# A change to a kernel

A Trainium2 kernel in raw Bass. Each change is traced through the code before it is run; then its result is given, and at the end why.

## The inputs

The reference program's inputs, by name, type and shape:

~~~text
L0_attn_x: float32 [4, 512, 128]
L0_attn_mask: int32 [4, 128]
L0_attn_Wq: float32 [128, 128]
L0_attn_bq: float32 [128]
L0_attn_Wk: float32 [128, 128]
L0_attn_bk: float32 [128]
L0_attn_Wv: float32 [128, 128]
L0_attn_bv: float32 [128]
L0_attn_Wo: float32 [128, 128]
L0_attn_bo: float32 [128]
L0_attn_embK: float32 [129, 8]
L0_attn_embV: float32 [129, 8]
L0_ffn_w_gate: float32 [352, 128]
L0_ffn_w_up: float32 [352, 128]
L0_ffn_w_down: float32 [128, 352]
~~~

## The kernel

This version passes the check below. Parts that the changes do not touch are left out, as marked.

~~~python
from contextlib import ExitStack
import concourse.bass as bass
from concourse import mybir
F32 = mybir.dt.float32
BF16 = mybir.dt.bfloat16
U32 = mybir.dt.uint32
ALU = mybir.AluOpType
ACT = mybir.ActivationFunctionType
AX = mybir.AxisListType
B, S, H = 4, 512, 128
NH, DK = 16, 8
MRP = 64
VOCAB = 2 * MRP + 1
F = 352
BLK = 16
P = 128
QT = S // P
UNITS = B * QT
HEADS = UNITS * NH
GRP = 4
GROUPS = HEADS // GRP
PAIRS = [(0, 0), (0, 1), (1, 0), (1, 1), (0, 2), (2, 0)]
ROWS = len(PAIRS) * DK
KCOLS = S + 3 * P
QKCOLS = S + KCOLS
HALF = 2 * P
WIN = 2 * P
AHEAD = 3
LRING = 4
PRING = 2 * NH
BRING = 4
DRING = 2
XT = 3 * P - 1
FCH = [(0, P), (P, P), (2 * P, F - 2 * P)]
LN_EPS = 1e-5
TINY = 1e-12
BELOW_ONE = 1.0 - 2.0 ** -24
ROUND = 0.75 * 2.0 ** 23
EXPONENT = 0x7F800000
BIG = 3.0e38
LAG_EXP, LAG_T, LAG_EV, LAG_PV = 1, 3, 4, 8
UNIT_JOBS = {"xq": 7, "gate": 8, "up": 10, "ht": 21, "down": 22, "pvt": 28, "at": 41, "wo": 47}
BATCH_JOBS = {"xn": 1, "q": 2, "k": 14, "v": 17}
RELV, RELV_SLOTS = 20, 12
RELV_STEPS = 16
W_SLOT = 3
TAIL = 52
SLOTS = HEADS - NH + TAIL
def due(n, offset):
    u, o = divmod(n - offset, NH)
    return u if o == 0 and 0 <= u < UNITS else None
def due_batch(n, offset):
    b, o = divmod(n - offset, QT * NH)
    return b + 1 if o == 0 and 0 <= b < B - 1 else None
def plan_jobs():
    jobs = [("wqk", -1), ("xn", 0), ("q", 0), ("k", 0), ("v", 0)]
    for n in range(SLOTS):
        if 0 <= n - W_SLOT < 3:
            jobs.append(("wffn", n - W_SLOT))
        jobs += [(name, due(n, at)) for name, at in UNIT_JOBS.items() if due(n, at) is not None]
        jobs += [(name, due_batch(n, at)) for name, at in BATCH_JOBS.items() if due_batch(n, at) is not None]
    return {job: i for i, job in enumerate(jobs)}
def build(nc, x, Wq, bq, Wk, bk, Wv, bv, Wo, bo, embK, embV, w_gate, w_up, w_down, out):
    JOB = plan_jobs()
    x_u = x.rearrange("b (t p) h -> (b t) p h", p=P)
    out_u = out.rearrange("b (t p) h -> (b t) p h", p=P)
    with ExitStack() as ctx:
        def sb(name, shape, dt=F32):
            return ctx.enter_context(nc.sbuf_tensor(name, shape, dt))
        def bank(name):
            return ctx.enter_context(nc.psum_tensor(name, [P, 512], F32))
        def sem(name):
            return ctx.enter_context(nc.semaphore(name))
        d_parts = nc.dram_tensor("d_parts", (2, 3, P, QKCOLS), BF16).ap()
        d_skew = nc.dram_tensor("d_skew", (BRING, GRP, P, WIN), F32).ap()
        d_embv = nc.dram_tensor("d_embv", (XT, DK), F32).ap()
        d_ends = nc.dram_tensor("d_ends", (2, NH, DK), F32).ap()
        d_table = nc.dram_tensor("d_table", (len(PAIRS), DK, P), BF16).ap()
# ... lines 79 to 93 left out
        xn = sb("xn", [P, UNITS, P])
        xnT = sb("xnT", [P, S + MRP])
        qk32 = sb("qk32", [P, QKCOLS])
        qk_parts = sb("qk_parts", [P, 3, QKCOLS], BF16)
# ... lines 98 to 111 left out
        xq = sb("xq", [P, P])
# ... lines 113 to 117 left out
        ffn_e = sb("ffn_e", [P, P])
        ffn_f = sb("ffn_f", [P, P])
        ffn_gate = sb("ffn_gate", [P, 2, P])
        pv_sb = sb("pv_sb", [P, 512])
# ... lines 122 to 129 left out
        WC = 6 * P + F
# ... lines 131 to 135 left out
        WB = WC // BLK
        at = 3 * WC + 4 * P
# ... lines 138 to 141 left out
        at = 4 * WC + UNITS * P + 6 * UNITS
# ... lines 143 to 146 left out
        at = at + 6 * P
        et_parts = spare[0:DK, at:at + 3 * P].bitcast(BF16).rearrange("d (a r) -> d a r", a=len(PAIRS))
        at = at + 3 * P
# ... lines 150 to 155 left out
        p_pv = bank("p_pv")
        p_rv = bank("p_rv")
        p_m = bank("p_m")
        s_x = [sem(f"x_loaded{i}") for i in range(2)]
# ... lines 160 to 172 left out
        s_pq = [sem(f"q_parts_written{i}") for i in range(2)]
        s_pk = [sem(f"k_parts_written{i}") for i in range(2)]
# ... lines 175 to 195 left out
        v_rt = sem("relative_value_tables_ready")
        a_xnT = sem("xnT_ready")
        a_qk = sem("qk32_ready")
        a_cast = sem("parts_cast")
        vg_sub = sem("parts_subtracted")
        v_vv = sem("values_ready")
        t_r = sem("rel_products_done")
# ... lines 203 to 210 left out
        t_pv = sem("pv_group_done")
        t_rv = sem("rel_values_done")
        m_full = sem("job_written")
        m_free = sem("job_read")
        v_q = [sem("quant_x_vector_steps"), sem("quant_h_vector_steps")]
        g_q = [sem("quant_x_pool_steps"), sem("quant_h_pool_steps")]
        g_f = sem("silu_pool_steps")
        v_f = sem("silu_reciprocals")
        a_pv = sem("pv_copied")
        v_rel = sem("rel_values_transposed")
        g_att = sem("attention_steps")
        g_end = sem("end_steps")
        quant = [(xq[:, :], xqT[:, :], xq[:, :], P), (t_a[:, :], t_b[:, :], hq[:, :], F)]
        def job_full(eng, name, i):
            eng.wait_ge(m_full, JOB[(name, i)] + 1)
        def job_free(eng, name, i):
            if JOB[(name, i)]:
                eng.wait_ge(m_free, JOB[(name, i)])
        def window_pieces(qt):
            if qt == 0:
                return [(P, None, 320), (0, P, P), (448, MRP, MRP)]
            if qt == QT - 1:
                return [(0, None, 256), (448, None, 64), (256, 0, 192)]
            if qt == 1:
                return [(256, None, 256), (0, 0, 256)]
            return [(0, None, 2), (128, 0, 256)]
        pieces = [len(window_pieces(qt)) for qt in range(QT)]
        def acc_before(n):
            u, h = divmod(n, NH)
            return sum(pieces[v % QT] for v in range(u)) * NH + h * pieces[u % QT]
        def rel_needs(eng, n_group):
            hb = n_group * GRP // (2 * NH)
            eng.wait_ge(s_ql[hb % 2], 16 * 12 * (hb // 2 + 1))
        block = ctx.enter_context(nc.Block())
        @block.sync
        def _(sp):
# ... lines 247 to 271 left out
            def zero_background(i):
                sp.dma_start(d_skew[i].rearrange("g p c -> p g c"),
                             zeros[:, :].unsqueeze(1).to_broadcast([P, GRP, WIN])).then_inc(s_z, 16)
            zero_background(0)
            sp.wait_ge(v_et, 9)
            sp.dma_start(d_table.rearrange("a d r -> d a r"), et_parts[:, :, :]).then_inc(s_etw, 16)
            def write_q_parts(b):
                sp.wait_ge(vg_sub, 4 * b + 2)
                sp.wait_ge(a_cast, 4 * b + 2)
                if b >= 2:
                    sp.wait_ge(s_ql[0], 16 * 12 * (b - 1))
                    sp.wait_ge(s_ql[1], 16 * 12 * (b - 1))
                sp.dma_start(d_parts[b % 2].rearrange("a p c -> p a c")[:, :, 0:S],
                             qk_parts[:, :, 0:S]).then_inc(s_pq[b % 2], 16)
            def write_k_parts(b):
                sp.wait_ge(vg_sub, 4 * b + 4)
                sp.wait_ge(a_cast, 4 * b + 4)
                if b >= 2:
                    sp.wait_ge(s_kl[b % 2], 16 * 12 * (b // 2))
                sp.dma_start(d_parts[b % 2].rearrange("a p c -> p a c")[:, :, S:QKCOLS],
                             qk_parts[:, :, S:QKCOLS]).then_inc(s_pk[b % 2], 16)
            def load_k(b, i):
                if i == 0:
                    sp.wait_ge(s_pk[b % 2], 16 * (b // 2 + 1))
                    if b >= 2:
                        sp.wait_ge(t_s, NH * QT * (b - 1))
                e, g = divmod(i, len(PAIRS))
                r0, a = e * ROWS + g * DK, PAIRS[g][1]
                src = d_parts[b % 2, a].rearrange("(m e d) c -> e d m c", e=2, d=DK)[e, :, :, S:QKCOLS]
                sp.dma_start(k_st[r0:r0 + DK, b % 2, :, :], src).then_inc(s_kl[b % 2], 16)
            def load_q(hb, i):
                b = hb // 2
                if i == 0:
                    sp.wait_ge(s_pq[b % 2], 16 * (b // 2 + 1))
                    sp.wait_ge(g_qz, 1 if hb == 0 else 2)
                    if hb >= 2:
                        sp.wait_ge(t_s, 2 * NH * (hb - 1))
                e, g = divmod(i, len(PAIRS))
                r0, a = e * ROWS + g * DK, PAIRS[g][0]
                c0 = HALF * (hb % 2)
                src = d_parts[b % 2, a].rearrange("(m e d) c -> e d m c", e=2, d=DK)[e, :, :, c0:c0 + HALF]
                sp.dma_start(q_st[r0:r0 + DK, hb % 2, e::2, :], src).then_inc(s_ql[hb % 2], 16)
            def write_d(g):
                sp.wait_ge(g_d, 2 * (g + 1))
                if g < BRING:
                    sp.wait_ge(s_z, 16 * (g + 1))
                if g >= BRING:
                    sp.wait_ge(s_br[g % BRING], 16 * (g // BRING))
                dst = bass.AP(d_skew.tensor, d_skew.offset + (g % BRING) * GRP * P * WIN,
                              [[WIN + 1, P], [P * WIN, GRP], [1, P]])
                sp.dma_start(dst, d_rows[:, g % DRING, :, :]).then_inc(s_dw[g % BRING], 16)
            def load_window(g):
                sp.wait_ge(s_dw[g % BRING], 16 * (g // BRING + 1))
                if g >= BRING:
                    sp.wait_ge(v_l, GRP * (g - BRING + 1))
                sp.dma_start(win[:, g % BRING, :, :], d_skew[g % BRING].rearrange("g p c -> p g c"))\
                  .then_inc(s_br[g % BRING], 16)
# ... lines 329 to 380 left out
        def _(pool):
# ... lines 382 to 400 left out
            def finish_weights():
                pool.wait_ge(v_w, 7)
                pool.tensor_tensor(w_t, w_t, w_m, ALU.subtract).then_inc(g_w, 1)
                pool.wait_ge(g_w, 1)
                pool.tensor_tensor(w_t.rearrange("p (b k) -> p b k", k=BLK), w_t.rearrange("p (b k) -> p b k", k=BLK),
                                   w_scale.unsqueeze(2).to_broadcast([P, WB, BLK]), ALU.mult).then_inc(g_w, 1)
            def split_first(b, step, lo, hi):
                pool.wait_ge(a_cast, 4 * b + step + 1)
                pool.tensor_tensor(qk32[:, lo:hi], qk32[:, lo:hi], qk_parts[:, 0, lo:hi], ALU.subtract).then_inc(vg_sub, 1)
            def split_second(b, step, lo, hi):
                pool.wait_ge(vg_sub, 4 * b + step + 1)
                pool.wait_ge(a_cast, 4 * b + step + 2)
                pool.tensor_tensor(qk_parts[:, 2, lo:hi], qk32[:, lo:hi], qk_parts[:, 1, lo:hi], ALU.subtract)\
                    .then_inc(vg_sub, 1)
            def quant_t(kind, u, src):
                t, _, _, width = quant[kind]
                nb = width // BLK
                pool.wait_ge(v_q[kind], 6 * u + 3)
                if u:
                    pool.wait_ge(g_q[kind], 3 * u)
                    if kind == 0:
                        pool.wait_ge(m_full, JOB[("xq", u - 1)] + 1)
                pool.tensor_tensor(t.rearrange("p (b k) -> p b k", k=BLK), src.rearrange("p (b k) -> p b k", k=BLK),
                                   qrecip[:, kind, 0:nb].unsqueeze(2).to_broadcast([P, nb, BLK]), ALU.mult)\
                    .then_inc(g_q[kind], 1)
            def finish_quant(kind, u):
                t, m, dst, width = quant[kind]
                nb = width // BLK
                pool.wait_ge(v_q[kind], 6 * (u + 1))
                if u and kind == 1:
                    pool.wait_ge(m_full, JOB[("ht", u - 1)] + 1)
                pool.tensor_tensor(t, t, m, ALU.subtract).then_inc(g_q[kind], 1)
                pool.wait_ge(g_q[kind], 3 * u + 2)
                pool.tensor_tensor(dst.rearrange("p (b k) -> p b k", k=BLK), t.rearrange("p (b k) -> p b k", k=BLK),
                                   qscale[:, kind, 0:nb].unsqueeze(2).to_broadcast([P, nb, BLK]), ALU.mult)\
                    .then_inc(g_q[kind], 1)
            def d_rows_of(g):
                pool.wait_ge(a_r, g + 1)
                if g:
                    pool.wait_ge(g_d, 2 * g)
                rows = d_rows[:, g % DRING, :, :]
                pool.tensor_tensor(steps[:, :, :], band[:, :].unsqueeze(1).to_broadcast([P, GRP, P]),
                                   rows[:, :, 0:1].to_broadcast([P, GRP, P]), ALU.mult).then_inc(g_d, 1)
                pool.wait_ge(g_d, 2 * g + 1)
                pool.tensor_tensor(rows, rows, steps[:, :, :], ALU.add).then_inc(g_d, 1)
# ... lines 446 to 449 left out
            for n in range(SLOTS):
# ... lines 451 to 457 left out
                    finish_quant(0, u)
                u = due(n, 13)
                if u is not None:
                    pool.wait_ge(v_f, 6 * u + 4)
                    pool.wait_ge(m_free, JOB[("up", u)] + 1)
                    pool.tensor_tensor(f_g[:, :], f_g[:, :], f_e[:, :], ALU.mult).then_inc(g_f, 1)
                u = due(n, 16)
                if u is not None:
                    quant_t(1, u, f_g[:, :])
                u = due(n, 19)
                if u is not None:
                    finish_quant(1, u)
                u = due(n, 25)
                if u is not None:
                    pool.wait_ge(v_f, 6 * u + 6)
                    if u >= 2:
                        pool.wait_ge(g_end, 2 * (u - 1))
                    pool.tensor_tensor(ffn_gate[:, u % 2, :], ffn_f[:, :], ffn_e[:, :], ALU.mult).then_inc(g_f, 1)
                v = due(n, 38)
                if v is not None:
                    pool.wait_ge(v_rel, v + 1)
                    if v == 0:
                        pool.wait_ge(v_const, 3)
                    pool.wait_ge(m_free, JOB[("pvt", v)] + 1)
                    own = own_row[:, :].unsqueeze(1).unsqueeze(3).to_broadcast([P, NH, GRP, DK])
                    pool.tensor_tensor(relT[:, :, :, :], relT[:, :, :, :], own, ALU.mult).then_inc(g_att, 1)
                    for i in range(GRP):
                        pool.wait_ge(g_att, 6 * v + 1 + i)
                        pool.tensor_tensor(pv_q[:, :, :], pv_q[:, :, :], relT[:, :, i, :], ALU.add).then_inc(g_att, 1)
                    pool.wait_ge(g_att, 6 * v + 5)
                    if v:
                        pool.wait_ge(m_full, JOB[("at", v - 1)] + 1)
                    pool.tensor_tensor(att[:, :].rearrange("p (h d) -> p h d", d=DK), pv_q[:, :, :],
                                       rinv[:, :].unsqueeze(2).to_broadcast([P, NH, DK]), ALU.mult).then_inc(g_att, 1)
                v = due(n, 49)
                if v is not None:
                    y = y_end[:, v % 2, :]
                    pool.wait_ge(m_free, JOB[("wo", v)] + 1)
                    pool.wait_ge(g_f, 2 * (v + 1))
                    pool.tensor_tensor(y, y, ffn_gate[:, v % 2, :], ALU.mult).then_inc(g_end, 1)
                    pool.wait_ge(g_end, 2 * v + 1)
                    pool.wait_ge(s_xe, 16 * (v + 1))
                    pool.tensor_tensor(y, y, x_end[:, :], ALU.add).then_inc(g_end, 1)
                b = due_batch(n, BATCH_JOBS["q"] + 1)
                if b:
                    split_first(b, 0, 0, S)
                b = due_batch(n, BATCH_JOBS["q"] + 7)
                if b:
                    split_second(b, 0, 0, S)
                b = due_batch(n, BATCH_JOBS["k"] + 9)
                if b:
                    split_first(b, 2, S, QKCOLS)
                b = due_batch(n, BATCH_JOBS["k"] + 13)
                if b:
                    split_second(b, 2, S, QKCOLS)
        @block.scalar
        def _(act):
            act.wait_ge(v_ln, 2)
            act.wait_ge(v_const, 2)
            act.activation(rstd[:, 0, 0:QT], mv[:, 0:QT, 1], ACT.Sqrt, bias=eps[:, 0:1]).then_inc(a_ln, 1)
            job_full(act, "wqk", -1)
            act.activation(wT[:, :, :].rearrange("p a b -> p (a b)"), p_m[:, :], ACT.Copy).then_inc(m_free, 1)
            def copy_xnT(b):
                if b:
                    act.wait_ge(m_full, JOB[("v", b - 1)] + 1)
                job_full(act, "xn", b)
                act.activation(xnT[:, 0:S], p_m[:, :], ACT.Copy)
                act.activation(xnT[:, S:S + MRP], p_m[:, 0:MRP], ACT.Copy).then_inc(m_free, 1)
            def copy_q(b):
                if b:
                    act.wait_ge(vg_sub, 4 * b - 2)
                else:
                    act.wait_ge(s_bias, 16 * 2)
                job_full(act, "q", b)
                act.activation(qk32[:, 0:S], p_m[:, :], ACT.Identity, bias=bias_col[:, 0:1]).then_inc(m_free, 1)
            def copy_k(b):
                job_full(act, "k", b)
                if b:
                    act.wait_ge(vg_sub, 4 * b)
                else:
                    act.wait_ge(v_kb, 1)
                act.activation(qk32[:, S:S + 448], p_m[:, MRP:S], ACT.Identity, bias=bias_col[:, 3:4])
                act.activation(qk32[:, S + 448:2 * S], p_m[:, 0:MRP], ACT.Identity, bias=bias_col[:, 2:3])
                act.activation(qk32[:, 2 * S:QKCOLS], p_m[:, MRP:448], ACT.Identity, bias=bias_col[:, 2:3])\
                   .then_inc(m_free, 1)
            def cast_first(b, name):
                s_p, lo, hi = (s_pq, 0, S) if name == "q" else (s_pk, S, QKCOLS)
                act.wait_ge(m_free, JOB[(name, b)] + 1)
                if b:
                    act.wait_ge(s_p[(b - 1) % 2], 16 * ((b - 1) // 2 + 1))
                act.activation(qk_parts[:, 0, lo:hi], qk32[:, lo:hi], ACT.Copy).then_inc(a_cast, 1)
            def cast_second(b, name):
                step, lo, hi = (0, 0, S) if name == "q" else (2, S, QKCOLS)
                act.wait_ge(vg_sub, 4 * b + step + 1)
                act.activation(qk_parts[:, 1, lo:hi], qk32[:, lo:hi], ACT.Copy).then_inc(a_cast, 1)
            def probs(n):
                act.wait_ge(v_l, n + 1)
                act.activation(lrow[:, n % LRING, :], lrow[:, n % LRING, :], ACT.Exp, bias=mins[:, n % 8, 3:4],
                               scale=-1.0).then_inc(a_p, 1)
            def copy_probs(n):
                act.wait_ge(t_t, n + 1)
                if n >= PRING:
                    act.wait_ge(t_pv, 2 * ((n - PRING) // GRP + 1))
                    act.wait_ge(t_rv, RELV_STEPS * ((n - PRING) // NH + 1))
                act.activation(pT[:, n % PRING, :, :].rearrange("p a b -> p (a b)"), p_t[n % 2][:, :], ACT.Copy)\
                   .then_inc(a_t, 1)
            def copy_rel(g):
                act.wait_ge(t_r, 2 * (g + 1))
                if g >= DRING:
                    act.wait_ge(s_dw[(g - DRING) % BRING], 16 * ((g - DRING) // BRING + 1))
                act.activation(d_rows[:, g % DRING, :, :].rearrange("p a b -> p (a b)"), p_r[:, :], ACT.Copy)\
                   .then_inc(a_r, 1)
            copy_xnT(0)
            copy_q(0)
            cast_first(0, "q")
            cast_second(0, "q")
            copy_k(0)
            cast_first(0, "k")
            cast_second(0, "k")
            act.wait_ge(v_ln, 9)
            act.activation(rstd[:, 0, QT:UNITS], mv[:, QT:UNITS, 1], ACT.Sqrt, bias=eps[:, 0:1]).then_inc(a_ln, 1)
            for g in range(AHEAD):
                copy_rel(g)
            def copy_weights(k):
                job_full(act, "wffn", k)
                if k < 2:
                    act.activation(gate_up_w[:, k, :], p_m[:, 0:F], ACT.Copy).then_inc(m_free, 1)
                else:
                    act.activation(down_w[:, 0:2, :].rearrange("p a b -> p (a b)"), p_m[:, 0:2 * P], ACT.Copy)
                    act.activation(down_w[0:96, 2, :], p_m[0:96, 2 * P:3 * P], ACT.Copy).then_inc(m_free, 1)
            for n in range(SLOTS):
# ... lines 589 to 609 left out
                if u is not None:
                    job_full(act, "ht", u)
                    act.activation(hqT[:, 0:2, :].rearrange("p a b -> p (a b)"), p_m[:, 0:2 * P], ACT.Copy)
                    act.activation(hqT[0:96, 2, :], p_m[0:96, 2 * P:3 * P], ACT.Copy).then_inc(m_free, 1)
                u = due(n, UNIT_JOBS["down"])
                if u is not None:
                    job_full(act, "down", u)
                    if u:
                        act.wait_ge(g_f, 2 * u)
                    act.activation(ffn_e[:, :], p_m[:, 0:P], ACT.Exp, scale=-1.0)
                    act.activation(ffn_f[:, :], p_m[:, 0:P], ACT.Copy).then_inc(m_free, 1)
                b = due_batch(n, BATCH_JOBS["xn"])
                if b:
                    copy_xnT(b)
                b = due_batch(n, BATCH_JOBS["q"])
                if b:
                    copy_q(b)
                    cast_first(b, "q")
                b = due_batch(n, BATCH_JOBS["q"] + 3)
                if b:
                    cast_second(b, "q")
                b = due_batch(n, BATCH_JOBS["k"])
                if b:
                    copy_k(b)
                    cast_first(b, "k")
                b = due_batch(n, BATCH_JOBS["k"] + 11)
                if b:
                    cast_second(b, "k")
                v = due(n, 22)
                if v is not None:
                    act.wait_ge(t_pv, 2 * GRP * (v + 1))
                    act.activation(pv_sb[:, :], p_pv[:, :], ACT.Copy).then_inc(a_pv, 1)
                v = due(n, UNIT_JOBS["at"])
                if v is not None:
                    job_full(act, "at", v)
                    act.activation(attT[:, :], p_m[:, 0:P], ACT.Copy).then_inc(m_free, 1)
        @block.vector
        def _(dve):
            dve.memset(p_pv[:, :], 0.0).then_inc(v_const, 1)
            dve.memset(eps[:, :], LN_EPS).then_inc(v_const, 1)
            def ln_statistics(u0, u1, done):
                for u in range(u0, u1):
                    last = dve.bn_stats(stats[:, u, :], xs[:, u, :])
                last.then_inc(v_ln, 1)
                dve.wait_ge(v_ln, done + 1)
                for u in range(u0, u1):
                    last = dve.bn_aggr(mv[:, u, :], stats[:, u, :])
                last.then_inc(v_ln, 1)
            def ln_normalise(u0, u1, part, done):
                dve.wait_ge(a_ln, part)
                dve.reciprocal(rstd[:, 1, u0:u1], rstd[:, 0, u0:u1]).then_inc(v_ln, 1)
                dve.wait_ge(v_ln, done + 1)
                for u in range(u0, u1):
                    dve.tensor_scalar(xn[:, u, :], xs[:, u, :], mv[:, u, 0:1], rstd[:, 1, u:u + 1],
                                      ALU.subtract, ALU.mult).then_inc(v_ln, 1)
# ... lines 665 to 678 left out
            dve.wait_ge(v_et, 3)
            dve.tensor_tensor(et_d[:, :], et_d[:, :], et_parts[:, first, :], ALU.subtract).then_inc(v_et, 1)
            dve.wait_ge(v_et, 4)
            dve.tensor_copy(et_parts[:, second, :], et_d[:, :]).then_inc(v_et, 1)
            dve.wait_ge(v_et, 5)
            dve.tensor_tensor(et_parts[:, third, :], et_d[:, :], et_parts[:, second, :], ALU.subtract).then_inc(v_et, 1)
            for i in range(len(PAIRS)):
                if i not in (first, second, third):
                    dve.tensor_copy(et_parts[:, i, :], et_parts[:, (first, second)[order[i]], :]).then_inc(v_et, 1)
            for step, lo, hi in ((0, 0, S), (2, S, QKCOLS)):
                dve.wait_ge(a_cast, step + 1)
                dve.tensor_tensor(qk32[:, lo:hi], qk32[:, lo:hi], qk_parts[:, 0, lo:hi], ALU.subtract).then_inc(vg_sub, 1)
                dve.wait_ge(vg_sub, step + 1)
                dve.wait_ge(a_cast, step + 2)
                dve.tensor_tensor(qk_parts[:, 2, lo:hi], qk32[:, lo:hi], qk_parts[:, 1, lo:hi], ALU.subtract)\
                   .then_inc(vg_sub, 1)
                if step == 0:
                    dve.wait_ge(s_x[1], 16)
                    ln_statistics(QT, UNITS, 7)
            dve.wait_ge(s_vb, 16 * 3)
            dve.tensor_tensor(v_bias[:, 0, :], v_bias[:, 0, :], ends_v[:, 0, :], ALU.add)
            dve.tensor_tensor(v_bias[:, 1, :], v_bias[:, 1, :], ends_v[:, 1, :], ALU.add)
            dve.tensor_tensor(v_bias[0:64, 2, :], v_bias[0:64, 2, :], ends_v[0:64, 1, :], ALU.add)
            dve.tensor_tensor(v_bias[64:P, 2, :], v_bias[64:P, 2, :], ends_v[64:P, 0, :], ALU.add).then_inc(v_vb, 1)
            def write_values(b):
                job_full(dve, "v", b)
                if b == 0:
                    dve.wait_ge(g_ones, 1)
                    dve.wait_ge(v_vb, 1)
                else:
                    dve.wait_ge(t_pv, 2 * GRP * QT * (b - 1))
                v4 = p_m[:, :].rearrange("p (t h d) -> p t h d", t=QT, d=DK)
                for t in range(QT - 1):
                    for e in range(2):
                        dve.tensor_tensor(vv[:, b % 2, 3 * e + t, :, 0:DK], v4[:, t],
                                          v_bias[:, e, :].rearrange("p (h d) -> p h d", d=DK), ALU.add)
                dve.tensor_tensor(vv[:, b % 2, 6, :, 0:DK], v4[:, QT - 1],
                                  v_bias[:, 2, :].rearrange("p (h d) -> p h d", d=DK), ALU.add)\
                   .then_inc(m_free, 1)
# ... lines 718 to 735 left out
            def row_minimum(n):
                dve.wait_ge(v_acc, acc_before(n + 1))
                dve.tensor_reduce(mins[:, n % 8, 3:4], mins[:, n % 8, 0:pieces[n // NH % QT]], AX.X, ALU.min)\
                   .then_inc(v_l, 1)
            def quant_max(kind, u, src):
                width = quant[kind][3]
                dve.tensor_reduce(amax[:, kind, 0:width // BLK], src.rearrange("p (b k) -> p b k", k=BLK), AX.X, ALU.max,
                                  apply_absolute_value=True).then_inc(v_q[kind], 1)
            def quant_scale(kind, u):
                nb = quant[kind][3] // BLK
                dve.wait_ge(v_q[kind], 6 * u + 1)
                if u:
                    dve.wait_ge(g_q[kind], 3 * u)
                dve.tensor_scalar(qscale[:, kind, 0:nb], amax[:, kind, 0:nb], 1.0 / 6.0, TINY, ALU.mult, ALU.max)\
                   .then_inc(v_q[kind], 1)
            def quant_recip(kind, u):
                nb = quant[kind][3] // BLK
                dve.wait_ge(v_q[kind], 6 * u + 2)
                dve.reciprocal(qrecip[:, kind, 0:nb], qscale[:, kind, 0:nb]).then_inc(v_q[kind], 1)
            def quant_exponent(kind, u):
                t, m, _, _ = quant[kind]
                dve.wait_ge(g_q[kind], 3 * u + 1)
                if kind == 0 and u:
                    dve.wait_ge(m_full, JOB[("up", u - 1)] + 1)
                dve.tensor_scalar(m.bitcast(U32), t.bitcast(U32), EXPONENT, None, ALU.bitwise_and).then_inc(v_q[kind], 1)
            def quant_m(kind, u):
                m = quant[kind][1]
                dve.wait_ge(v_q[kind], 6 * u + 4)
                dve.tensor_scalar(m, m, 1.0, ROUND, ALU.max, ALU.mult).then_inc(v_q[kind], 1)
            def quant_round(kind, u):
                t, m, _, _ = quant[kind]
                dve.wait_ge(v_q[kind], 6 * u + 5)
                dve.scalar_tensor_tensor(out=t, in0=t, scalar=BELOW_ONE, in1=m, op0=ALU.mult, op1=ALU.add)\
                   .then_inc(v_q[kind], 1)
# ... lines 770 to 790 left out
            for n in range(SLOTS):
# ... lines 792 to 834 left out
                if u is not None:
                    dve.wait_ge(m_free, JOB[("gate", u)] + 1)
                    dve.tensor_scalar(f_e[:, :], f_e[:, :], 1.0, None, ALU.add).then_inc(v_f, 1)
                for i in range(3):
                    u = due(n, 10 + i)
                    if u is not None:
                        dve.wait_ge(v_f, 6 * u + 1)
                        third = f_e[:, i * F // 3:(i + 1) * F // 3]
                        dve.reciprocal(third, third).then_inc(v_f, 1)
                u = due(n, 11)
                if u is not None:
                    job_full(dve, "up", u)
                    dve.tensor_tensor(f_g[:, :], f_g[:, :], p_m[:, 0:F], ALU.mult).then_inc(m_free, 1)
                u = due(n, 14)
                if u is not None:
                    dve.wait_ge(g_f, 2 * u + 1)
                    quant_max(1, u, f_g[:, :])
                u = due(n, 15)
                if u is not None:
# ... lines 854 to 857 left out
                u = due(n, 18)
                if u is not None:
                    quant_round(1, u)
                u = due(n, 23)
                if u is not None:
                    dve.wait_ge(m_free, JOB[("down", u)] + 1)
                    dve.tensor_scalar(ffn_e[:, :], ffn_e[:, :], 1.0, None, ALU.add).then_inc(v_f, 1)
                u = due(n, 24)
                if u is not None:
                    dve.wait_ge(v_f, 6 * u + 5)
                    dve.reciprocal(ffn_e[:, :], ffn_e[:, :]).then_inc(v_f, 1)
                v = due(n, RELV + RELV_SLOTS)
                if v is not None:
                    dve.wait_ge(t_rv, RELV_STEPS * (v + 1))
# ... lines 872 to 875 left out
                if v is not None:
# ... lines 877 to 879 left out
                        dve.wait_ge(g_att, 6 * v)
                    dve.reciprocal(rinv[:, :], pvt[:, :, DK])
                    dve.tensor_copy(pv_q[:, :, :], pvt[:, :, 0:DK]).then_inc(m_free, 1)
                b = due_batch(n, BATCH_JOBS["v"] + 1)
                if b:
                    write_values(b)
        @block.tensor
        def _(pe):
            def turn(dst, src, last=None):
                rows = src.shape[0]
                return pe.transpose(dst, src, ident[0:rows, 0:rows])
            pe.wait_ge(g_ident, 2)
            pe.wait_ge(s_w, 16 * 4)
            for i in range(4):
                last = turn(p_m[:, i * P:(i + 1) * P], w_att[:, i, :])
            last.then_inc(m_full, 1)
            def turn_weights(k):
                if k == 0:
                    pe.wait_ge(g_w, 2)
                job_free(pe, "wffn", k)
                for c, (r0, rn) in enumerate(FCH):
                    if k < 2:
                        last = turn(p_m[:, r0:r0 + rn], w_t[0:rn, (3 * k + c) * P:(3 * k + c + 1) * P])
                    else:
                        last = turn(p_m[0:rn, c * P:(c + 1) * P], w_t[:, 6 * P + r0:6 * P + r0 + rn])
                last.then_inc(m_full, 1)
            def turn_xn(b):
                job_free(pe, "xn", b)
                for t in range(QT):
                    pe.wait_ge(v_ln, QT * b + t + (7 if b else 4))
                    last = turn(p_m[:, t * P:(t + 1) * P], xn[:, QT * b + t, :])
                last.then_inc(m_full, 1)
            def project(name, b, w):
                job_free(pe, name, b)
                pe.matmul(p_m[:, :], wT[:, w, :], xnT[:, 0:S], start=True, stop=True).then_inc(m_full, 1)
            def project_v(b):
                job_free(pe, "v", b)
                for t in range(QT):
                    last = pe.matmul(p_m[:, t * P:(t + 1) * P], xnT[:, MRP + t * P:MRP + (t + 1) * P], wT[:, 2, :],
                                     start=True, stop=True)
                last.then_inc(m_full, 1)
            def stack(n):
                u, h = divmod(n, NH)
                return q_st[:, (u // 2) % 2, h, (u % 2) * P:(u % 2 + 1) * P]
            def rel_scores(g, half):
                if half == 0:
                    if g * GRP % (2 * NH) == 0:
                        rel_needs(pe, g)
                    if g:
                        pe.wait_ge(a_r, g)
                for j in (2 * half, 2 * half + 1):
                    last = pe.matmul(p_r[:, j * P:(j + 1) * P], stack(g * GRP + j), rel_k[:, :], start=True, stop=True)
                last.then_inc(t_r, 1)
            def scores(n):
                u, h = divmod(n, NH)
                b, qt = divmod(u, QT)
                if n % (QT * NH) == 0:
                    pe.wait_ge(s_kl[b % 2], 16 * 12 * (b // 2 + 1))
                if n >= 2:
                    pe.wait_ge(v_acc, acc_before(n - 1))
                left = P * qt
                if left:
                    pe.matmul(p_s[n % 2][:, 0:left], stack(n), k_st[:, b % 2, h // 2, S:S + left], start=True, stop=True)
                pe.matmul(p_s[n % 2][:, left:S], stack(n), k_st[:, b % 2, h // 2, left:S], start=True, stop=True)\
                  .then_inc(t_s, 1)
            def turn_probs(n):
                pe.wait_ge(a_p, n + 1)
                if n >= 2:
                    pe.wait_ge(a_t, n - 1)
                for t in range(QT):
                    last = turn(p_t[n % 2][:, t * P:(t + 1) * P], lrow[:, n % LRING, t * P:(t + 1) * P])
                last.then_inc(t_t, 1)
            def pv(g, half):
# ... lines 953 to 955 left out
                if gh == 0 and qt == 0:
                    pe.wait_ge(m_free, JOB[("v", b)] + 1)
                if gh == 0 and u:
                    pe.wait_ge(a_pv, u)
                if g == 0:
                    pe.wait_ge(v_const, 1)
                for t in (2 * half, 2 * half + 1):
                    kind = 6 if t == QT - 1 else t if t < qt else 3 + t
                    for j in range(GRP):
                        h = GRP * gh + j
                        last = pe.matmul(p_pv[32 * j:32 * j + DK + 1, gh * P:(gh + 1) * P], vv[:, b % 2, kind, h, :],
                                         pT[:, (g * GRP + j) % PRING, t, :], start=(t == 0), stop=(t == QT - 1))
                last.then_inc(t_pv, 1)
            def rel_values(u, step):
                c8, side = divmod(step, 2)
# ... lines 971 to 1000 left out
            for n in range(SLOTS):
# ... lines 1002 to 1051 left out
                    project_v(b)
                v = due(n, UNIT_JOBS["pvt"])
                if v is not None:
                    pe.wait_ge(a_pv, v + 1)
                    job_free(pe, "pvt", v)
                    for g in range(GRP):
                        last = turn(p_m[:, g * P:(g + 1) * P], pv_sb[:, g * P:(g + 1) * P])
                    last.then_inc(m_full, 1)
                v = due(n, UNIT_JOBS["at"])
                if v is not None:
                    pe.wait_ge(g_att, 6 * (v + 1))
                    job_free(pe, "at", v)
                    turn(p_m[:, 0:P], att[:, :]).then_inc(m_full, 1)
                v = due(n, UNIT_JOBS["wo"])
                if v is not None:
                    job_free(pe, "wo", v)
                    pe.matmul(p_m[:, 0:P], attT[:, :], wT[:, 3, :], start=True, stop=True).then_inc(m_full, 1)
_INS = ["x", "Wq", "bq", "Wk", "bk", "Wv", "bv", "Wo", "bo", "embK", "embV"]
_FFN = ["w_gate", "w_up", "w_down"]
def kernel(**inputs):
# ... lines 1072 to 1077 left out
    for name in ["L0_attn_" + n for n in _INS] + ["L0_ffn_" + n for n in _FFN]:
        a = _np.ascontiguousarray(inputs[name])
        arrays[f"in_{name}"] = a
        args.append(nc.dram_tensor(f"in_{name}", a.shape, _mybir.dt.from_np(a.dtype), kind="ExternalInput").ap())
    args.append(nc.dram_tensor("out_0", (4, 512, 128), _mybir.dt.float32, kind="ExternalOutput").ap())
# ... lines 1083 to 1086 left out
~~~

## The check

Each version is built for the chip and then run in the instruction-level simulator with its race detector on. The run must end, and the outputs must be finite and agree with the reference within bounds. A version can fail by a data race, a semaphore race, a deadlock, NaN or inf, wrong values, a read of memory that it has not written, or a refusal by the build. The simulator fills memory that was never written with NaN and refuses most reads of bytes that still belong to an earlier tile.

## Change 1, to the kernel above

~~~diff
--- before.py
+++ after.py
@@ -39,8 +39,8 @@
 EXPONENT = 0x7F800000
 BIG = 3.0e38
 LAG_EXP, LAG_T, LAG_EV, LAG_PV = 1, 3, 4, 8
-UNIT_JOBS = {"xq": 7, "gate": 8, "up": 10, "ht": 21, "down": 22, "pvt": 28, "at": 41, "wo": 47}
-BATCH_JOBS = {"xn": 1, "q": 2, "k": 14, "v": 17}
+UNIT_JOBS = {"xq": 7, "gate": 8, "up": 10, "ht": 29, "down": 32, "pvt": 28, "at": 41, "wo": 47}
+BATCH_JOBS = {"xn": 1, "q": 4, "v": 17, "k": 20}
 RELV, RELV_SLOTS = 20, 12
 RELV_STEPS = 16
 W_SLOT = 3
@@ -196,7 +196,8 @@
         v_rt = sem("relative_value_tables_ready")
         a_xnT = sem("xnT_ready")
         a_qk = sem("qk32_ready")
-        a_cast = sem("parts_cast")
+        a_cast = sem("q_parts_cast")
+        v_cast = sem("k_parts_cast")
         vg_sub = sem("parts_subtracted")
         v_vv = sem("values_ready")
         t_r = sem("rel_products_done")
@@ -216,7 +217,7 @@
         g_q = [sem("quant_x_pool_steps"), sem("quant_h_pool_steps")]
         g_f = sem("silu_pool_steps")
         v_f = sem("silu_reciprocals")
-        a_pv = sem("pv_copied")
+        v_pv = sem("pv_copied")
         v_rel = sem("rel_values_transposed")
         g_att = sem("attention_steps")
         g_end = sem("end_steps")
@@ -277,7 +278,7 @@
             sp.dma_start(d_table.rearrange("a d r -> d a r"), et_parts[:, :, :]).then_inc(s_etw, 16)
             def write_q_parts(b):
                 sp.wait_ge(vg_sub, 4 * b + 2)
-                sp.wait_ge(a_cast, 4 * b + 2)
+                sp.wait_ge(a_cast, 2 * b + 2)
                 if b >= 2:
                     sp.wait_ge(s_ql[0], 16 * 12 * (b - 1))
                     sp.wait_ge(s_ql[1], 16 * 12 * (b - 1))
@@ -285,7 +286,7 @@
                              qk_parts[:, :, 0:S]).then_inc(s_pq[b % 2], 16)
             def write_k_parts(b):
                 sp.wait_ge(vg_sub, 4 * b + 4)
-                sp.wait_ge(a_cast, 4 * b + 4)
+                sp.wait_ge(v_cast, 2 * b + 2)
                 if b >= 2:
                     sp.wait_ge(s_kl[b % 2], 16 * 12 * (b // 2))
                 sp.dma_start(d_parts[b % 2].rearrange("a p c -> p a c")[:, :, S:QKCOLS],
@@ -404,12 +405,14 @@
                 pool.wait_ge(g_w, 1)
                 pool.tensor_tensor(w_t.rearrange("p (b k) -> p b k", k=BLK), w_t.rearrange("p (b k) -> p b k", k=BLK),
                                    w_scale.unsqueeze(2).to_broadcast([P, WB, BLK]), ALU.mult).then_inc(g_w, 1)
-            def split_first(b, step, lo, hi):
-                pool.wait_ge(a_cast, 4 * b + step + 1)
+            def split_first(b, name):
+                cast, step, lo, hi = (a_cast, 0, 0, S) if name == "q" else (v_cast, 2, S, QKCOLS)
+                pool.wait_ge(cast, 2 * b + 1)
                 pool.tensor_tensor(qk32[:, lo:hi], qk32[:, lo:hi], qk_parts[:, 0, lo:hi], ALU.subtract).then_inc(vg_sub, 1)
-            def split_second(b, step, lo, hi):
+            def split_second(b, name):
+                cast, step, lo, hi = (a_cast, 0, 0, S) if name == "q" else (v_cast, 2, S, QKCOLS)
                 pool.wait_ge(vg_sub, 4 * b + step + 1)
-                pool.wait_ge(a_cast, 4 * b + step + 2)
+                pool.wait_ge(cast, 2 * b + 2)
                 pool.tensor_tensor(qk_parts[:, 2, lo:hi], qk32[:, lo:hi], qk_parts[:, 1, lo:hi], ALU.subtract)\
                     .then_inc(vg_sub, 1)
             def quant_t(kind, u, src):
@@ -467,7 +470,7 @@
                 u = due(n, 19)
                 if u is not None:
                     finish_quant(1, u)
-                u = due(n, 25)
+                u = due(n, 36)
                 if u is not None:
                     pool.wait_ge(v_f, 6 * u + 6)
                     if u >= 2:
@@ -498,18 +501,18 @@
                     pool.wait_ge(g_end, 2 * v + 1)
                     pool.wait_ge(s_xe, 16 * (v + 1))
                     pool.tensor_tensor(y, y, x_end[:, :], ALU.add).then_inc(g_end, 1)
-                b = due_batch(n, BATCH_JOBS["q"] + 1)
-                if b:
-                    split_first(b, 0, 0, S)
+                b = due_batch(n, BATCH_JOBS["q"] + 3)
+                if b:
+                    split_first(b, "q")
                 b = due_batch(n, BATCH_JOBS["q"] + 7)
                 if b:
-                    split_second(b, 0, 0, S)
-                b = due_batch(n, BATCH_JOBS["k"] + 9)
-                if b:
-                    split_first(b, 2, S, QKCOLS)
-                b = due_batch(n, BATCH_JOBS["k"] + 13)
-                if b:
-                    split_second(b, 2, S, QKCOLS)
+                    split_second(b, "q")
+                b = due_batch(n, BATCH_JOBS["k"] + 3)
+                if b:
+                    split_first(b, "k")
+                b = due_batch(n, BATCH_JOBS["k"] + 7)
+                if b:
+                    split_second(b, "k")
         @block.scalar
         def _(act):
             act.wait_ge(v_ln, 2)
@@ -520,6 +523,7 @@
             def copy_xnT(b):
                 if b:
                     act.wait_ge(m_full, JOB[("v", b - 1)] + 1)
+                    act.wait_ge(m_full, JOB[("k", b - 1)] + 1)
                 job_full(act, "xn", b)
                 act.activation(xnT[:, 0:S], p_m[:, :], ACT.Copy)
                 act.activation(xnT[:, S:S + MRP], p_m[:, 0:MRP], ACT.Copy).then_inc(m_free, 1)
@@ -540,16 +544,14 @@
                 act.activation(qk32[:, S + 448:2 * S], p_m[:, 0:MRP], ACT.Identity, bias=bias_col[:, 2:3])
                 act.activation(qk32[:, 2 * S:QKCOLS], p_m[:, MRP:448], ACT.Identity, bias=bias_col[:, 2:3])\
                    .then_inc(m_free, 1)
-            def cast_first(b, name):
-                s_p, lo, hi = (s_pq, 0, S) if name == "q" else (s_pk, S, QKCOLS)
-                act.wait_ge(m_free, JOB[(name, b)] + 1)
-                if b:
-                    act.wait_ge(s_p[(b - 1) % 2], 16 * ((b - 1) // 2 + 1))
-                act.activation(qk_parts[:, 0, lo:hi], qk32[:, lo:hi], ACT.Copy).then_inc(a_cast, 1)
-            def cast_second(b, name):
-                step, lo, hi = (0, 0, S) if name == "q" else (2, S, QKCOLS)
-                act.wait_ge(vg_sub, 4 * b + step + 1)
-                act.activation(qk_parts[:, 1, lo:hi], qk32[:, lo:hi], ACT.Copy).then_inc(a_cast, 1)
+            def cast_first(b):
+                act.wait_ge(m_free, JOB[("q", b)] + 1)
+                if b:
+                    act.wait_ge(s_pq[(b - 1) % 2], 16 * ((b - 1) // 2 + 1))
+                act.activation(qk_parts[:, 0, 0:S], qk32[:, 0:S], ACT.Copy).then_inc(a_cast, 1)
+            def cast_second(b):
+                act.wait_ge(vg_sub, 4 * b + 1)
+                act.activation(qk_parts[:, 1, 0:S], qk32[:, 0:S], ACT.Copy).then_inc(a_cast, 1)
             def probs(n):
                 act.wait_ge(v_l, n + 1)
                 act.activation(lrow[:, n % LRING, :], lrow[:, n % LRING, :], ACT.Exp, bias=mins[:, n % 8, 3:4],
@@ -569,11 +571,9 @@
                    .then_inc(a_r, 1)
             copy_xnT(0)
             copy_q(0)
-            cast_first(0, "q")
-            cast_second(0, "q")
+            cast_first(0)
+            cast_second(0)
             copy_k(0)
-            cast_first(0, "k")
-            cast_second(0, "k")
             act.wait_ge(v_ln, 9)
             act.activation(rstd[:, 0, QT:UNITS], mv[:, QT:UNITS, 1], ACT.Sqrt, bias=eps[:, 0:1]).then_inc(a_ln, 1)
             for g in range(AHEAD):
@@ -624,21 +624,13 @@
                 b = due_batch(n, BATCH_JOBS["q"])
                 if b:
                     copy_q(b)
-                    cast_first(b, "q")
-                b = due_batch(n, BATCH_JOBS["q"] + 3)
-                if b:
-                    cast_second(b, "q")
+                    cast_first(b)
+                b = due_batch(n, BATCH_JOBS["q"] + 5)
+                if b:
+                    cast_second(b)
                 b = due_batch(n, BATCH_JOBS["k"])
                 if b:
                     copy_k(b)
-                    cast_first(b, "k")
-                b = due_batch(n, BATCH_JOBS["k"] + 11)
-                if b:
-                    cast_second(b, "k")
-                v = due(n, 22)
-                if v is not None:
-                    act.wait_ge(t_pv, 2 * GRP * (v + 1))
-                    act.activation(pv_sb[:, :], p_pv[:, :], ACT.Copy).then_inc(a_pv, 1)
                 v = due(n, UNIT_JOBS["at"])
                 if v is not None:
                     job_full(act, "at", v)
@@ -685,16 +677,28 @@
             for i in range(len(PAIRS)):
                 if i not in (first, second, third):
                     dve.tensor_copy(et_parts[:, i, :], et_parts[:, (first, second)[order[i]], :]).then_inc(v_et, 1)
-            for step, lo, hi in ((0, 0, S), (2, S, QKCOLS)):
-                dve.wait_ge(a_cast, step + 1)
-                dve.tensor_tensor(qk32[:, lo:hi], qk32[:, lo:hi], qk_parts[:, 0, lo:hi], ALU.subtract).then_inc(vg_sub, 1)
-                dve.wait_ge(vg_sub, step + 1)
-                dve.wait_ge(a_cast, step + 2)
-                dve.tensor_tensor(qk_parts[:, 2, lo:hi], qk32[:, lo:hi], qk_parts[:, 1, lo:hi], ALU.subtract)\
-                   .then_inc(vg_sub, 1)
-                if step == 0:
-                    dve.wait_ge(s_x[1], 16)
-                    ln_statistics(QT, UNITS, 7)
+            dve.wait_ge(a_cast, 1)
+            dve.tensor_tensor(qk32[:, 0:S], qk32[:, 0:S], qk_parts[:, 0, 0:S], ALU.subtract).then_inc(vg_sub, 1)
+            dve.wait_ge(vg_sub, 1)
+            dve.wait_ge(a_cast, 2)
+            dve.tensor_tensor(qk_parts[:, 2, 0:S], qk32[:, 0:S], qk_parts[:, 1, 0:S], ALU.subtract).then_inc(vg_sub, 1)
+            dve.wait_ge(s_x[1], 16)
+            ln_statistics(QT, UNITS, 7)
+            def cast_k_first(b):
+                dve.wait_ge(m_free, JOB[("k", b)] + 1)
+                if b:
+                    dve.wait_ge(s_pk[(b - 1) % 2], 16 * ((b - 1) // 2 + 1))
+                dve.tensor_copy(qk_parts[:, 0, S:QKCOLS], qk32[:, S:QKCOLS]).then_inc(v_cast, 1)
+            def cast_k_second(b):
+                dve.wait_ge(vg_sub, 4 * b + 3)
+                dve.tensor_copy(qk_parts[:, 1, S:QKCOLS], qk32[:, S:QKCOLS]).then_inc(v_cast, 1)
+            k32, k1, k2, k3 = qk32[:, S:QKCOLS], *(qk_parts[:, i, S:QKCOLS] for i in range(3))
+            cast_k_first(0)
+            dve.wait_ge(v_cast, 1)
+            dve.tensor_tensor(k32, k32, k1, ALU.subtract).then_inc(vg_sub, 1)
+            cast_k_second(0)
+            dve.wait_ge(v_cast, 2)
+            dve.tensor_tensor(k3, k32, k2, ALU.subtract).then_inc(vg_sub, 1)
             dve.wait_ge(s_vb, 16 * 3)
             dve.tensor_tensor(v_bias[:, 0, :], v_bias[:, 0, :], ends_v[:, 0, :], ALU.add)
             dve.tensor_tensor(v_bias[:, 1, :], v_bias[:, 1, :], ends_v[:, 1, :], ALU.add)
@@ -858,11 +862,11 @@
                 u = due(n, 18)
                 if u is not None:
                     quant_round(1, u)
-                u = due(n, 23)
+                u = due(n, 33)
                 if u is not None:
                     dve.wait_ge(m_free, JOB[("down", u)] + 1)
                     dve.tensor_scalar(ffn_e[:, :], ffn_e[:, :], 1.0, None, ALU.add).then_inc(v_f, 1)
-                u = due(n, 24)
+                u = due(n, 34)
                 if u is not None:
                     dve.wait_ge(v_f, 6 * u + 5)
                     dve.reciprocal(ffn_e[:, :], ffn_e[:, :]).then_inc(v_f, 1)
@@ -880,9 +884,19 @@
                         dve.wait_ge(g_att, 6 * v)
                     dve.reciprocal(rinv[:, :], pvt[:, :, DK])
                     dve.tensor_copy(pv_q[:, :, :], pvt[:, :, 0:DK]).then_inc(m_free, 1)
+                v = due(n, 22)
+                if v is not None:
+                    dve.wait_ge(t_pv, 2 * GRP * (v + 1))
+                    dve.tensor_copy(pv_sb[:, :], p_pv[:, :]).then_inc(v_pv, 1)
                 b = due_batch(n, BATCH_JOBS["v"] + 1)
                 if b:
                     write_values(b)
+                b = due_batch(n, BATCH_JOBS["k"] + 2)
+                if b:
+                    cast_k_first(b)
+                b = due_batch(n, BATCH_JOBS["k"] + 6)
+                if b:
+                    cast_k_second(b)
         @block.tensor
         def _(pe):
             def turn(dst, src, last=None):
@@ -956,7 +970,7 @@
                 if gh == 0 and qt == 0:
                     pe.wait_ge(m_free, JOB[("v", b)] + 1)
                 if gh == 0 and u:
-                    pe.wait_ge(a_pv, u)
+                    pe.wait_ge(v_pv, u)
                 if g == 0:
                     pe.wait_ge(v_const, 1)
                 for t in (2 * half, 2 * half + 1):
@@ -1052,7 +1066,7 @@
                     project_v(b)
                 v = due(n, UNIT_JOBS["pvt"])
                 if v is not None:
-                    pe.wait_ge(a_pv, v + 1)
+                    pe.wait_ge(v_pv, v + 1)
                     job_free(pe, "pvt", v)
                     for g in range(GRP):
                         last = turn(p_m[:, g * P:(g + 1) * P], pv_sb[:, g * P:(g + 1) * P])
~~~

### Trace

1. Hunks in order.
- Schedule: "ht" 21→29, "down" 22→32; "q" 2→4, "v" stays 17, "k" 14→20, with v listed before k. This alters JOB indices on bank p_m.
- Semaphores: a_cast now counts q casts only; v_cast is new for k casts; a_pv becomes v_pv.
- SP: `write_q_parts` waits a_cast 2b+2; `write_k_parts` waits v_cast 2b+2.
- Pool: splits choose their cast semaphore and the q splits get new slots; the `ffn_gate` product moves from offset 25 to 36.
- ACT: `copy_xnT` gains a wait on job k; k casts and the pv_sb copy leave; q's second cast moves to q+5.
- DVE: takes the k casts (batch 0 in the preamble, others at k+2 and k+6) and the p_pv→pv_sb copy; the ffn_e steps move from 23, 24 to 33, 34.
- PE: waits v_pv instead of a_pv.

2. Job order on p_m. Do the new offsets collide within a slot? Modulo 16 the unit jobs are 7, 8, 10, 13, 0, 12, 9, 15. Batch jobs fall at 1, 4, 17, 20 modulo 64. Only slot 4 holds two jobs: `("wffn", 1)`, then `("q", 1)`. ACT's weight copy, if anywhere in its loop, lies in unprinted lines before its printed q branch, so ACT agrees with the plan. PE's order there is left out; nothing is concluded from it.

3. xnT lifetime. With v(b) at 17 and k(b) at 20, is xnT overwritten before k reads it? `act.wait_ge(m_full, JOB[("k", b - 1)] + 1)` holds copy_xnT(b) behind that read. For batch 0 the fixed list still puts k (index 3) before v (4), and both waits stand.

4. q casts. Batch 0 gives a_cast 1, 2; batch 1 gives 3, 4; batch 3 gives 7, 8. Pool for b=1 waits 3 at slot 7, then vg_sub 5 and a_cast 4 at slot 11. ACT's second cast at slot 9 waits vg_sub 5. `write_q_parts(1)` waits vg_sub 6 and a_cast 4. Each number equals what its producer reaches, so the renumbering holds.

5. k casts, batch 0. DVE waits `m_free` ≥ 4: wqk, xn, q and k are all released by ACT, and copy_k(0) ends with the fourth increment. ACT reaches copy_k(0) after cast_second(0), which needs vg_sub 1, already given by DVE. Then v_cast 1, vg_sub 3, v_cast 2, vg_sub 4 follow, each own-engine read guarded by a wait. No cycle in the preamble. The `tensor_copy` is fp32 SBUF to bf16 SBUF, a cast VectorE supports.

6. k casts, b=1. DVE at slot 22 waits m_free for k(1) and s_pk[0] ≥ 16; Pool at 23 waits v_cast 3; DVE at 26 waits vg_sub 7; Pool at 27 waits vg_sub 7 and v_cast 4. copy_k(2) waits vg_sub 8, which Pool raises only after both casts have completed. The reuse of qk32 and qk_parts is covered.

7. The pv_sb copy. DVE waits `t_pv` ≥ 2·GRP·(v+1), reads PSUM and writes fp32 SBUF, which is legal for VectorE. PE's next writes to p_pv wait `v_pv` ≥ u, and the transpose waits v_pv ≥ v+1. PE's own instruction order puts pvt(v) ahead of the matmuls that complete t_pv for unit v+1, so pv_sb is not overwritten early; the skill page on TensorE states that matmuls start and complete in program order.

8. ht and down data. Unit u's hq is finished at 16u+19; the job at 16u+29 reads it; the next finish is at 16u+35 and waits m_full for ht(u). hqT is read by down(u), whose job precedes ht(u+1). Both buffers are safe by the job counter.

9. v_f was a single count with 6 steps per unit: one ffn-gate add on f_e, three reciprocals at offsets 10, 11, 12, then the ffn_e add and the ffn_e reciprocal. The old ffn_e steps sat at 23, 24, before the next unit's reciprocals at 26, 27, 28. Do offsets 33 and 34 keep that numbering? The printed waits still say `dve.wait_ge(v_f, 6 * u + 1)`, `6 * u + 5`, and on Pool `6 * u + 4`, `6 * u + 6`.

10. Unit 0 by hand. After the f_e add v_f = 1; slots 10, 11 and 12 each wait for 1 and bring it to 4. Pool at 13 waits for 4. All fine.

11. Unit 1 by hand. The f_e add for u=1, which comes before the slot-26 reciprocal (its `due` line is left out, but it waits the gate job at slot 24 and must precede the reciprocals), brings v_f to 5. At slot 26, i=0, u=1, DVE executes `dve.wait_ge(v_f, 7)`. The missing two increments are unit 0's `ffn_e` add and reciprocal, now at DVE slots 33 and 34, later in the same instruction stream.

12. Could another engine supply them? The printed increments of v_f are all on DVE. The six per unit exactly match the constants 1, 4, 5 and 6 of the passing version, so a hidden extra increment would contradict those waits. DVE executes its stream in order, so slot 33 is never reached while slot 26 is waiting. The value stays 5 and the wait for 7 never ends.

13. Is the wait perhaps reached only on some schedules? `due(26, 10)` = divmod(16, 16) = (1, 0), so u=1 with UNITS = 16: unconditional. The stop is independent of timing.

14. g_f has the same trouble. Pool now does f_g for unit 0 at 13 (1), f_g for unit 1 at 29 (2), ffn_gate for unit 0 at 36 (3). DVE at slot 30 waits `2 * u + 1` = 3, while only 2 has been given. Pool's 36 needs v_f 6, which needs DVE's slots 33 and 34, behind slot 30. That is a second cycle, one that would remain even if v_f counted correctly.

15. A middle unit, u=5: at slot 90 DVE would need v_f 31. By then units 0–4 have given 20, unit 5's add 1, and the ffn_e pairs of units 0 to 3 (slots up to 82) 8, totalling 29. The shortfall of two is permanent, not confined to the first trip.

16. Weighing. The k-cast move, the pv copy, the xnT reuse and the renumbered a_cast all close. The first certain fault is DVE's wait for v_f ≥ 7 at slot 26, with v_f stuck at 5; g_f at slot 30 is behind it. No printed access before that is unordered. Other engines then stall on DVE's row minima and p_m releases. The forecast is a hang: the run will not end.

Verdict before the run: it deadlocks (chance of passing: 2 in 100).

### Result

The version deadlocked.

~~~text
DeadlockException: Deadlock detected!
simulate(): machine quiescent with 22 timeline(s) still parked — deadlock:
  core 0 I-193: parked on SemWait { wait: SyncWait { sync_type: semaphore, id: 158, ant_name: Some("d_rows_done"), wait_mode: sem_ge_imm, wait_value: Some(20), wait_reg: None }, receive_overhead_ns: 0 }
  core 0 I-1971: parked on SemWait { wait: SyncWait { sync_type: semaphore, id: 161, ant_name: Some("score_rows_done"), wait_mode: sem_ge_imm, wait_value: Some(28), wait_reg: None }, receive_overhead_ns: 8 }
  core 0 I-4154: parked on SemWait { wait: SyncWait { sync_type: semaphore, id: 174, ant_name: Some("silu_reciprocals"), wait_mode: sem_ge_imm, wait_value: Some(7), wait_reg: None }, receive_overhead_ns: 7 }
  core 0 I-7006: parked on SemWait { wait: SyncWait { sync_type: semaphore, id: 168, ant_name: Some("job_read"), wait_mode: sem_ge_imm, wait_value: Some(18), wait_reg: None }, receive_overhead_ns: 29 }
[cut]
~~~

## Trying a fix

Steps 11 and 14 found it: `silu_reciprocals` parked at 7 is DVE's `v_f` wait for unit 1. A repair that keeps the moves must separate or recount both moved streams. `g_f` stays one counter; parked `job_read` 18 is likely `("pvt", 0)` behind `("up", 1)`.

~~~diff
--- before.py
+++ after.py
@@ -218,4 +218,5 @@
         g_f = sem("silu_pool_steps")
         v_f = sem("silu_reciprocals")
+        v_down = sem("down_silu_steps")
         v_pv = sem("pv_copied")
         v_rel = sem("rel_values_transposed")
@@ -462,5 +463,5 @@
                 u = due(n, 13)
                 if u is not None:
-                    pool.wait_ge(v_f, 6 * u + 4)
+                    pool.wait_ge(v_f, 4 * u + 4)
                     pool.wait_ge(m_free, JOB[("up", u)] + 1)
                     pool.tensor_tensor(f_g[:, :], f_g[:, :], f_e[:, :], ALU.mult).then_inc(g_f, 1)
@@ -473,5 +474,5 @@
                 u = due(n, 36)
                 if u is not None:
-                    pool.wait_ge(v_f, 6 * u + 6)
+                    pool.wait_ge(v_down, 2 * u + 2)
                     if u >= 2:
                         pool.wait_ge(g_end, 2 * (u - 1))
@@ -497,5 +498,5 @@
                     y = y_end[:, v % 2, :]
                     pool.wait_ge(m_free, JOB[("wo", v)] + 1)
-                    pool.wait_ge(g_f, 2 * (v + 1))
+                    pool.wait_ge(g_f, min(2 * v + 3, 2 * UNITS))
                     pool.tensor_tensor(y, y, ffn_gate[:, v % 2, :], ALU.mult).then_inc(g_end, 1)
                     pool.wait_ge(g_end, 2 * v + 1)
@@ -616,5 +617,5 @@
                     job_full(act, "down", u)
                     if u:
-                        act.wait_ge(g_f, 2 * u)
+                        act.wait_ge(g_f, 2 * u + 1)
                     act.activation(ffn_e[:, :], p_m[:, 0:P], ACT.Exp, scale=-1.0)
                     act.activation(ffn_f[:, :], p_m[:, 0:P], ACT.Copy).then_inc(m_free, 1)
@@ -843,5 +844,5 @@
                     u = due(n, 10 + i)
                     if u is not None:
-                        dve.wait_ge(v_f, 6 * u + 1)
+                        dve.wait_ge(v_f, 4 * u + 1)
                         third = f_e[:, i * F // 3:(i + 1) * F // 3]
                         dve.reciprocal(third, third).then_inc(v_f, 1)
@@ -852,5 +853,5 @@
                 u = due(n, 14)
                 if u is not None:
-                    dve.wait_ge(g_f, 2 * u + 1)
+                    dve.wait_ge(g_f, max(1, 2 * u))
                     quant_max(1, u, f_g[:, :])
                 u = due(n, 15)
@@ -866,9 +867,9 @@
                 if u is not None:
                     dve.wait_ge(m_free, JOB[("down", u)] + 1)
-                    dve.tensor_scalar(ffn_e[:, :], ffn_e[:, :], 1.0, None, ALU.add).then_inc(v_f, 1)
+                    dve.tensor_scalar(ffn_e[:, :], ffn_e[:, :], 1.0, None, ALU.add).then_inc(v_down, 1)
                 u = due(n, 34)
                 if u is not None:
-                    dve.wait_ge(v_f, 6 * u + 5)
-                    dve.reciprocal(ffn_e[:, :], ffn_e[:, :]).then_inc(v_f, 1)
+                    dve.wait_ge(v_down, 2 * u + 1)
+                    dve.reciprocal(ffn_e[:, :], ffn_e[:, :]).then_inc(v_down, 1)
                 v = due(n, RELV + RELV_SLOTS)
                 if v is not None:
~~~

Each unit now gives four `v_f` and two `v_down` increments. On Pool, the `f_g` product is `g_f` count 1, then 2u; the `ffn_gate` product is 2u+3, ending at 32. An unprinted ACT gate wait of 2u-1 would still be met, by slot 16u+4, and would still cover the earlier `f_g` product. The main risk is a hidden `v_f` wait or another hidden `g_f` number. Chance of passing: 80 in 100.

The patched version passed the check.

The pass confirms that separating the `v_f` chains and recounting `g_f` ends the hang; no run tests either alone, and the patched version was not run on a chip. It cures the fault, keeps the change's moves and gives up no overlap in printed lines. `2u+3` fails for unit 15, whose count is 32, as `min(2 * v + 3, 2 * UNITS)` allows. That ACT's gate job waits for a `g_f` count of 2u-1 is a guess about left-out lines. Splitting `g_f` too is another place.

## Why change 1 failed

A count such as `6 * u + 1`, part-way through two chains that share it, names a step only while their increments keep one order. The constants of `v_f` and `g_f` assumed each unit's output steps came before the next unit's. Offsets 23 and 24, ahead of 26, and 25, ahead of 29, protected that.

The code and the message decide the case. A chip would hang as well: the Trainium skill's page on debugging hangs names unsatisfiable semaphore waits as a cause.

The trace in hindsight. The trace's forecast was right, by the true cause: step 11 is the deciding step and holds.

Step 12's doubt about a hidden increment is settled, since the wait was never met. Step 14's second cycle stood behind the first and was not run. The patched version lacks it: `dve.wait_ge(g_f, max(1, 2 * u))` needs 2 at slot 30, and the pool stream gives 2 at slot 29.

Step 2's order on the tensor engine, step 7's order of "pvt" against the next unit's products, and the exact slot of the `f_e` add in step 11 rest on left-out lines.

To carry over. When a change moves steps to other slots, recount every semaphore that several chains share: in the new order, the count that a wait such as `6 * u + 1` asks for must still be reachable and must still imply the step that it guards. On one in-order stream a moved increment can end up behind the wait that needs it.
